# A change to a kernel

A Trainium2 kernel in raw Bass. Each change is traced through the code before it is run; then its result is given, and at the end why.

## The inputs

The reference program's inputs, by name, type and shape:

~~~text
x: float32 [32, 64, 512]
ctx_768: float32 [32, 512, 384]
mask_BxS2_bf1: bool [32, 512]
L0_xattn_Wq: float32 [512, 512]
L0_xattn_Wk: float32 [384, 512]
L0_xattn_Wv: float32 [384, 512]
L0_xattn_Wo: float32 [512, 512]
L0_attn_wq: float32 [512, 512]
L0_attn_wk: float32 [512, 512]
L0_attn_wv: float32 [512, 512]
L0_attn_wo: float32 [512, 512]
L0_ffn_w_router: float32 [512]
L0_ffn_W1: float32 [512, 2048]
L0_ffn_b1: float32 [2048]
L0_ffn_W2: float32 [2048, 512]
L0_ffn_b2: float32 [512]
~~~

## The kernel

This version passes the check below. Parts that the changes do not touch are left out, as marked.

~~~python
from contextlib import ExitStack
import numpy as np
import concourse.bass as bass
from concourse import mybir
F32 = mybir.dt.float32
F32R = mybir.dt.float32r
U8 = mybir.dt.uint8
ALU = mybir.AluOpType
ACT = mybir.ActivationFunctionType
AX_X = mybir.AxisListType.X
P = 128
HEADS = 16
BIG = 1.0e30
LN_EPS = 1e-5
# ... lines 15 to 24 left out
def perceiver_layer(nc, x, ctxT, mask, wq, wk, wv, wo, aq, ak, av, ao, router, w1, b1, w2, b2,
                    cos_tab, sin_tab, causal, same_in, before_in, fold_in, slot_in, out):
    B, SQ, D = x.shape
    _, C, SK = ctxT.shape
    HD = D // HEADS
    DT, CT, KT = D // P, C // P, SK // P
    G = B * SQ // P
    BPG = P // SQ
    CH = 4
    NCH = G // CH
    PAIRS = HEADS // 2
    SCALE = float(HD) ** -0.5
    xt = x.rearrange("b s d -> (b s) d").rearrange("(g p) d -> p g d", p=P)
    outt = out.rearrange("b s d -> (b s) d").rearrange("(g p) d -> p g d", p=P)
    stack = ExitStack()
    with stack:
# ... lines 41 to 45 left out
        psum = stack.enter_context(nc.psum_tensor("psum", [P, 8, 512], F32))
        bank = [psum[:, i, :] for i in range(8)]
# ... lines 48 to 51 left out
        tok = always("tok", [P, G, D], F32)
        ident = always("ident", [P, P], F32)
        epsb = always("epsb", [P, 1], F32)
        stats = always("stats", [P, CH, 6], F32)
        mv = always("mv", [P, CH, 2], F32)
        rstd, shift = always("rstd", [P, CH], F32), always("shift", [P, CH], F32)
        warms = always("warm", [P, 4], F32)
        warm = warms[:, 0:1]
# ... lines 60 to 62 left out
        base = always.at
        m = Map(nc, base)
        wk_h, wk_l = m("wk_h", [P, CT, D], F32R), m("wk_l", [P, CT, D], F32R)
        wv_h, wv_l = m("wv_h", [P, CT, D], F32R), m("wv_l", [P, CT, D], F32R)
        wo_at = m.at
        wo_h, wo_l = m("wo_h", [P, DT, D], F32R), m("wo_l", [P, DT, D], F32R)
# ... lines 69 to 71 left out
        wk_r, wv_r = m("wk_r", [P, CT, D], F32), m("wv_r", [P, CT, D], F32)
        wq_r = m("wq_r", [P, DT, D], F32)
        wq_h, wq_l = m("wq_h", [P, DT, D], F32R), m("wq_l", [P, DT, D], F32R)
        wo_r = m("wo_r", [P, DT, D], F32)
        xn = m("xn", [P, CH, D], F32)
        xnT_h, xnT_l = m("xnT_h", [P, DT, CH * P], F32R), m("xnT_l", [P, DT, CH * P], F32R)
        end1 = m.at
        s_w = [sem(f"p1_wq{k}") for k in range(DT)]
        s_wkv = [sem(f"p1_w{i}") for i in range(3)]
        s_x0 = [sem(f"p1_x0_{t}") for t in range(CH)]
        s_x = [sem(f"p1_x{i}") for i in range(NCH)]
        s_id = sem("p1_id")
        s_eps = sem("p1_eps")
        s_st, s_var, s_sd, s_rs, s_xn = sem("p1_st"), sem("p1_var"), sem("p1_sd"), sem("p1_rs"), sem("p1_xn")
        s_rc = sem("p1_rc")
        s_tr, s_hi, s_lo = sem("p1_tr"), sem("p1_hi"), sem("p1_lo")
        s_q, s_qm, s_qe = sem("p1_q"), sem("p1_qm"), sem("p1_qe")
        s_wh, s_wl = sem("p1_wh"), sem("p1_wl")
        s_pw = sem("p1_pw")
# ... lines 91 to 118 left out
        s_cx = sem("p2_cx")
# ... lines 120 to 140 left out
        def pe_item(pe, g, q, m, parts=range(CT)):
            kind, t, par = item_of(q, m)
            i = GPT * g + q
            y = ctx_b if par else ctx_a
            if 0 in parts:
                if q % HALVES and m == 0:
                    pe.wait_ge(s_cx, 2 * (BPG * g + q // HALVES + 2))
                if not (isinstance(i, int) and i < 0 and m < 2):
                    pe.wait_ge(s_KVe, 4 * i + 3 + m)
            for c in parts:
                if kind == "K":
                    ops = [(w[:, c, t * P:(t + 1) * P], y[:, e, c, :]) for w, e in ((wk_h, 0), (wk_l, 0), (wk_h, 1))]
                else:
                    ops = [(y[:, e, c, t * P:(t + 1) * P], w[:, c, :]) for w, e in ((wv_h, 0), (wv_l, 0), (wv_h, 1))]
                for n, (stat, mov) in enumerate(ops):
                    ins = pe.matmul(KV_bank[m % 2], stat, mov, start=(c == 0 and n == 0),
                                    stop=(c == CT - 1 and n == PRODUCTS - 1))
            if CT - 1 in parts:
                ins.then_inc(s_KV, 1)
# ... lines 160 to 174 left out
        def pe_values(pe, g, q, first, place=PV_bank):
# ... lines 176 to 190 left out
        def pe_turn(pe, g, q, r, first=False):
# ... lines 192 to 198 left out
        def pe_outputs(pe, g, place=Wo_bank):
            pe.wait_ge(s_Ol, GPT * g)
            pe.wait_ge(s_mx, 4 * GPT * g + 1 if place is Wo_bank else 4 * GPT * g)
# ... lines 202 to 206 left out
        def pe_group(pe, g, q, first=False, fill=None, filled=None):
# ... lines 208 to 231 left out
        def act_norm(act, g, q, r):
            s = 4 * (GPT * g + q) + r
            act.wait_ge(s_ri, s + 1)
            act.activation(prob[:, r, :], prob[:, r, :], ACT.Copy, scale=rinv[:, r:r + 1]).then_inc(s_pn, 1)
        def act_turn(act, g, q, r, first=False):
# ... lines 237 to 240 left out
            act.activation(PT[:, r, :, :].rearrange("p k n -> p (k n)"), T_bank, ACT.Copy).then_inc(s_Pt, 1)
# ... lines 242 to 245 left out
        def act_outputs(act, g, q, first=False, place=PV_bank):
# ... lines 247 to 250 left out
            act.activation(outputs_part(OT_h, q), place[:, 0:2 * SQ].rearrange("p (c n) -> p c n", c=2),
                           ACT.Copy).then_inc(s_Oh, 1)
        def act_group(act, g, q, first=False, fill=None):
# ... lines 254 to 278 left out
        def dve_inverse(dve, g, q, r):
            dve.wait_ge(s_ex, 4 * (GPT * g + q) + r + 1)
            dve.reciprocal(rinv[:, r:r + 1], rsum[:, r:r + 1]).then_inc(s_ri, 1)
        def dve_outputs(dve, g, q, place=PV_bank):
            dve.wait_ge(s_Oh, GPT * g + q)
            dve.tensor_tensor(outputs_part(OT_l, q), place[:, 0:2 * SQ].rearrange("p (c n) -> p c n", c=2),
                              outputs_part(OT_h, q).bitcast(F32), ALU.subtract).then_inc(s_Ol, 1)
# ... lines 286 to 293 left out
        def dve_group(dve, g, q, first=False, fill=None):
# ... lines 295 to 314 left out
        def dve_stats(dve, g):
            dve.wait_ge(s_x1, g + 1)
            settle(dve)
            dve.bn_stats(st1[:], tok[:, bass.ds(g - 1, 1), :].rearrange("p a n -> p (a n)")).then_inc(s3_st, 1)
            dve.wait_ge(s3_st, g)
            settle(dve)
            dve.bn_aggr(mv1[:, 0, :], st1[:]).then_inc(s3_ag, 1)
# ... lines 322 to 324 left out
        def shifts(dve, tiles, count):
            dve.wait_ge(s3_sd, count)
            dve.reciprocal(rs3[:, tiles], rs3[:, tiles]).then_inc(s3_rs, 1)
            dve.wait_ge(s3_rs, count)
            dve.scalar_tensor_tensor(out=sh3[:, tiles], in0=mv3[:, tiles, 0], scalar=-1.0, in1=rs3[:, tiles],
                                     op0=ALU.mult, op1=ALU.mult).then_inc(s3_cu, 1)
        def layer_norm(act, t):
            act.wait_ge(s3_cu, 1 if isinstance(t, int) and t < G - 2 else 2)
            act.activation(xn3[:], tok[:, bass.ds(t, 1), :].rearrange("p a n -> p (a n)"), ACT.Identity,
                           bias=sh3[:, bass.ds(t, 1)], scale=rs3[:, bass.ds(t, 1)]).then_inc(s3_xn, 1)
        def dve_slot(dve, g, j, first=False, last=False, tail=False, fill=None):
            s = g * SPT + j
            c = slice(j % 4, j % 4 + 1)
            x = j - 4
            if not tail:
# ... lines 340 to 347 left out
                if not (last and j - 1 + AHEAD >= SPT) and not (first and j == 0):
                    dve_kv(dve, g, j - 1 + AHEAD)
            if fill:
                fill()
            if j == 7 and not first:
                dve.wait_ge(s_Wo, g)
                dve.wait_ge(s_xr, g * 16)
                dve.tensor_tensor(tok[:, bass.ds(g - 1, 1), :], Wo_bank[:].rearrange("p (a n) -> p a n", a=1),
# ... lines 356 to 364 left out
            if not (first and j < 2) and not (tail and j > 1):
                dve.wait_ge(s_Th, s - 1)
                dve.tensor_tensor(pt_half(j - 2, True), T_bank[j % 2].rearrange("p (k n) -> p k n", k=KT),
                                  pt_half(j - 2, False).bitcast(F32), ALU.subtract).then_inc(s_Tl, 1)
# ... lines 369 to 371 left out
            dve.reciprocal(rinv[:, c], rsum[:, c]).then_inc(s_ri, 1)
            if j == 11 and not first:
                dve_stats(dve, g)
        def sp_context(sp, g, b, first):
            n = g * BPG + b
            if not (first and b == 0):
                sp.wait_ge(s_cx, n * 2)
            settle(sp)
            sp.dma_start(ctx_r[:], ctxT[bass.ds(n, 1), :, :].rearrange("a (t p) n -> p (a t) n", p=P))\
                .then_inc(s_raw, 16)
            if not first:
                sp.wait_ge(s_mb, n - 1)
            settle(sp)
            sp.dma_start(mask8[:, b % BPG, :], mask[bass.ds(n, 1), :].broadcast_to([P, SK])).then_inc(s_mraw[b % BPG], 16)
        def sp_tile(sp, g, first, last):
            if last:
                for i, r, w in ((1, kw_r, ak), (0, qw_r, aq), (2, vw_r, av)):
                    sp.dma_start(r[:], w.rearrange("(t p) n -> p t n", p=P)).then_inc(s3_w[i], 16)
            else:
                sp_context(sp, g, 2, False)
# ... lines 392 to 394 left out
            sp.dma_start(xres[:], xt[:, bass.ds(g, 1), :]).then_inc(s_xr, 16)
            if not last:
                sp_context(sp, g, 3, False)
        def pool_ctx(pool, g, b, first):
            n = g * BPG + b
            y = ctx_b if b % BPG else ctx_a
            pool.wait_ge(s_raw, n * 16 + 16)
            if not (first and b < 2):
                pool.wait_ge(s_KV, 2 * 4 * (n - 1))
            settle(pool)
            pool.tensor_scalar(y[:, 0], ctx_r[:], 1.0, None, ALU.mult).then_inc(s_cx, 1)
            pool.wait_ge(s_cx, n * 2 + 1)
            settle(pool)
            pool.tensor_tensor(y[:, 1], ctx_r[:], y[:, 0].bitcast(F32), ALU.subtract).then_inc(s_cx, 1)
        def pool_q(pool, g, b, first):
            n = g * BPG + b
            if not (first and b < 2):
                pool.wait_ge(s_S, HALVES * (n - 1))
            qt = tok[:, bass.ds(g + b // BPG, 1), :].rearrange("p a (n b q) -> p (a n) b q", n=DT, b=BPG)
            settle(pool)
            pool.tensor_copy(q_b[:, b % BPG], qt[:, :, b % BPG, :]).then_inc(s_qb, 1)
        def pool_mask(pool, g, b, first):
            n = g * BPG + b
            pool.wait_ge(s_mraw[b % BPG], (g + b // BPG) * 16 + 16)
            if not (first and b < 2):
                pool.wait_ge(s_mx, 8 * (n - 1))
            settle(pool)
            pool.tensor_scalar(mbias[:, b % BPG, :], mask8[:, b % BPG, :], -1.0, -BIG, ALU.add, ALU.mult).then_inc(s_mb, 1)
        def pool_split(pool, h, l, r, pieces=range(DT)):
            for k in pieces:
                pool.tensor_scalar(h[:, k], r[:, k], 1.0, None, ALU.mult).then_inc(s3_wp, 1)
        def pool_rest(pool, h, l, r, done):
            pool.wait_ge(s3_wp, done)
            for k in range(DT):
                pool.tensor_tensor(l[:, k], r[:, k], h[:, k].bitcast(F32), ALU.subtract).then_inc(s3_wp, 1)
        def pool_tile(pool, g, first=False, last=False):
            for b in range(1, 2 if last else 3):
                pool_ctx(pool, g, b, first)
                pool_mask(pool, g, b, first)
                pool_q(pool, g, b, first)
# ... lines 435 to 451 left out
        m = Map(nc, ctx_end)
        x3_h, x3_l = m("x3_h", [P, 2, DT, P], F32R), m("x3_l", [P, 2, DT, P], F32R)
        s3_w = [sem(f"p3_w{i}") for i in range(4)]
        s3_c = sem("p3_const")
# ... lines 456 to 643 stand in the diff
            for i in range(BPG):
                rows = slice(i * SQ, (i + 1) * SQ)
                sp.dma_start(rope[rows, 0, :], cos_tab).then_inc(s3_c, 16)
                sp.dma_start(rope[rows, 1, :], sin_tab).then_inc(s3_c, 16)
# ... lines 648 to 650 left out
        def pool_cross(pool):
            tiles(pool, lambda g, first, last: pool_tile(pool, g, first, last))
# ... lines 653 to 662 left out
        def pe_cross(pe):
# ... lines 664 to 666 left out
            def tile(g, first, last):
                for q in range(GPT - 1 if last else GPT):
                    if last and q == GPT - 2:
                        pe_group(pe, g, q, first, fill=first_tokens, filled=(s3_xl, 1))
                    else:
                        pe_group(pe, g, q, first)
            pe_item(pe, 0, -1, 2)
            pe_item(pe, 0, -1, 3)
# ... lines 675 to 696 left out
        def act_cross(act):
# ... lines 698 to 700 left out
            def tile(g, first, last):
                for q in range(GPT - 1 if last else GPT):
                    act_group(act, g, q, first, fill=first_tokens if last and q == GPT - 2 else None)
                    if last and q == 0:
                        act.wait_ge(s3_mv, G - 2)
                        act.activation(rs3[:, 0:G - 2], mv3[:, 0:G - 2, 1], ACT.Sqrt, bias=epsb[:]).then_inc(s3_sd, 1)
                        act.activation(warm, epsb[:], ACT.Exp)
                    if last and q == 1:
                        act.wait_ge(s_cx, 2 * B)
                        layer_norm(act, 0)
                    if last and q == 2:
# ... lines 712 to 716 left out
        def dve_cross(dve):
            def first_tokens():
                dve_x(dve, 0, 0, T_bank)
            def tile(g, first, last):
                for q in range(GPT - 1 if last else GPT):
                    fill = None
                    if last and q == 1:
                        fill = lambda: shifts(dve, slice(0, G - 2), 1)
                    if last and q == 2:
                        fill = first_tokens
                    dve_group(dve, g, q, first, fill)
# ... lines 728 to 760 left out
        same, before, fold = m("same", [P, P], F32), m("before", [P, SQ], F32), m("fold", [P, SQ], F32)
# ... lines 762 to 786 left out
        m = Map(nc, base)
# ... lines 788 to 918 left out
        def act_x(act, t, par, place):
            act.wait_ge(s3_XT, t + 1)
            at_least(act, s3_V, t - 1)
            act.activation(x3_h[:, par].rearrange("p n c -> p (n c)"), place, ACT.Copy).then_inc(s3_xh, 1)
        def act3(act, t, par):
# ... lines 924 to 943 left out
            if isinstance(t, int) and t == 0:
# ... lines 945 to 948 left out
                act.activation(rs3[:, G - 2:G], mv3[:, G - 2:G, 1], ACT.Sqrt, bias=epsb[:]).then_inc(s3_sd, 1)
# ... lines 950 to 961 left out
            if has(t - 1):
                at_least(act, s3_Wo, t - 2)
                act.wait_ge(s3_PV, t)
                src, high, _ = o_block(1 - par)
                copy(high, src).then_inc(s3_oa, 1)
# ... lines 967 to 1023 left out
        def dve_o(dve, tile, buf, first_bank=0):
            src, high, low = o_block(buf, first_bank)
            dve.wait_ge(s3_oa, tile + 1)
            dve.tensor_tensor(low, src, high.bitcast(F32), ALU.subtract).then_inc(s3_od, 1)
        def dve3(dve, t, par):
# ... lines 1029 to 1076 left out
            if has(t):
# ... lines 1078 to 1082 left out
                dve.reciprocal(rc3[:, 1, :], rc3[:, 0, :]).then_inc(s3_rc, 1)
        def pool3(pool, t, par):
# ... lines 1085 to 1096 left out
            if has(t):
# ... lines 1098 to 1100 left out
                pool.tensor_tensor(s_, s_, mx3[:].rearrange("p (u a) -> p u a", a=1).broadcast_to([P, HEADS, SQ]),
                                   ALU.subtract).then_inc(s3_su, 1)
                pool.wait_ge(s3_rc, t + 1)
                settle(pool)
                pool.tensor_tensor(s_, s_, rc3[:, 1, :].rearrange("p (u a) -> p u a", a=1)
                                   .broadcast_to([P, HEADS, SQ]), ALU.mult).then_inc(s3_pn, 1)
# ... lines 1107 to 1178 left out
        def split_high(act, n, e):
            act.wait_ge(s5_w[e], 32 * (n // DEEP + 1) if isinstance(n, int) else (n - e) * (32 // DEEP) + 32)
            at_least(act, s5_Y, n - DEEP + 1)
            act.activation(w_h[:, e], w_r[e][:], ACT.Copy).then_inc(s5_wh, 1)
        def split_low(pool, n, e):
            pool.wait_ge(s5_wh, n + 1)
            settle(pool)
            pool.tensor_tensor(w_l[:, e], w_r[e][:], w_h[:, e].bitcast(F32), ALU.subtract).then_inc(s5_wl, 1)
# ... lines 1187 to 1199 left out
        def dve_dot(dve, n):
            dve.wait_ge(s4_xn, n + 1)
            at_least(dve, s4_s, n - 1)
            dve.tensor_tensor_reduce(dots[n % 2][:], xn4[:, SLOT_OF[n // CH], n % CH, :], router_sb[:], 1.0, 0.0,
                                     ALU.mult, ALU.add, s_all[:, n:n + 1]).then_inc(s4_s, 1)
        def dve_diagonal(dve, c):
# ... lines 1206 to 1208 left out
            dve.tensor_tensor(dg[c % 2][:], fold[:].rearrange("p (a n) -> p a n", a=1).broadcast_to([P, CH, SQ]),
                              s_all[:, c * CH:(c + 1) * CH].rearrange("p (t a) -> p t a", a=1)
                              .broadcast_to([P, CH, SQ]), ALU.mult).then_inc(s4_dg, 1)
# ... lines 1212 to 1219 left out
        def dve_compare(dve, c, tiles):
            dve.wait_ge(s4_R, c + 1)
            for t in tiles:
                row, own = bank4(c, 0)[:, t * SQ:(t + 1) * SQ], s_all[:, c * CH + t:c * CH + t + 1]
                dve.scalar_tensor_tensor(out=junk[:, 2 * t, :], in0=row, scalar=own, in1=ones[:],
                                         op0=ALU.is_gt, op1=ALU.mult, accum_out=r1[:, CH * c + t:CH * c + t + 1]).then_inc(s4_eq, 1)
                dve.scalar_tensor_tensor(out=junk[:, 2 * t + 1, :], in0=row, scalar=own, in1=before[:],
                                         op0=ALU.is_equal, op1=ALU.mult, accum_out=r2[:, CH * c + t:CH * c + t + 1]).then_inc(s4_eq, 1)
        def dve_one_hot(dve, c, tiles):
# ... lines 1229 to 1231 left out
            for t in tiles:
                n = CH * c + t
                dve.tensor_scalar(oh[:, c % 2, t, :], slot_no[:, t % 2, :], r1[:, n:n + 1], r2[:, n:n + 1],
                                  ALU.subtract, ALU.is_equal).then_inc(s4_oh, 1)
        def dve_low(dve, c, h):
            dve.wait_ge(s4_gh, 2 * c + h + 1)
            at = slice((2 * c + h) * P, (2 * c + h + 1) * P)
            dve.tensor_tensor(xs_l[:, :, at], bank4(c, 1 + h).rearrange("p (k n) -> p k n", k=DT),
                              xs_h[:, :, at].bitcast(F32), ALU.subtract).then_inc(s4_gl, 1)
        def act_normalize(act, c, tiles=range(CH)):
            for t in tiles:
                n = CH * c + t
                act.activation(xn4[:, SLOT_OF[c], t, :], tok[:, n, :], ACT.Identity, bias=nmr[:, n:n + 1],
                               scale=rs3[:, n:n + 1]).then_inc(s4_xn, 1)
        def act_high(act, c, h):
            act.wait_ge(s4_G, 2 * c + h + 1)
            at = slice((2 * c + h) * P, (2 * c + h + 1) * P)
            act.activation(xs_h[:, :, at], bank4(c, 1 + h).rearrange("p (k n) -> p k n", k=DT),
                           ACT.Copy).then_inc(s4_gh, 1)
        def act_one_hots(act, c):
            act.wait_ge(s4_T, c + 1)
            act.activation(ohT[:, c * CH:(c + 1) * CH, :], bank4(c, 3).rearrange("p (k n) -> p k n", k=CH),
                           ACT.Copy).then_inc(s4_oc, 1)
# ... lines 1255 to 1261 left out
        def pe_gather(pe, c, h):
# ... lines 1263 to 1266 left out
            for k in range(DT):
                for e in range(2):
                    mine = slice(e * BPG * KEEP, (e + 1) * BPG * KEEP)
# ... lines 1270 to 1275 left out
        def pe_transpose(pe, c):
# ... lines 1277 to 1279 left out
            for t in range(CH):
                ins = pe.transpose(bank4(c, 3)[:, t * P:(t + 1) * P], oh[:, c % 2, t, :], ident[:])
            ins.then_inc(s4_T, 1)
        LAST = G - 1
        PAR = LAST % 2
        first_hidden = bank[4]
        def hidden_part(pe, place, e, cols):
            there = slice(cols.start % (4 * P), cols.start % (4 * P) + cols.stop - cols.start)
# ... lines 1288 to 1292 left out
        def pe_end(pe):
            pe.wait_ge(s3_aq, G)
            pe.wait_ge(s3_od, LAST - 1)
            for n in range(DT):
                ins = pe.transpose(bank[0][:, n * P:(n + 1) * P], q_r[:, n * P:(n + 1) * P], ident[:])
            ins.then_inc(s3_Tq, 1)
            pe.wait_ge(s3_ak, G)
            for n in range(DT):
                ins = pe.transpose(bank[3][:, n * P:(n + 1) * P], k_r[:, n * P:(n + 1) * P], ident[:])
# ... lines 1302 to 1330 left out
            hidden_part(pe, first_hidden, 0, slice(0, 2 * P))
# ... lines 1332 to 1339 left out
        def act_end(act):
            copy = lambda o, i: act.activation(o, i, ACT.Copy)
# ... lines 1342 to 1353 left out
            last = sm[:, PAR].rearrange("p a b c d -> p (a b c d)")
            act.activation(last, last, ACT.Exp).then_inc(s3_ex, 1)
            act.wait_ge(s3_PV, LAST)
            src, high, _ = o_block(1 - PAR)
            copy(high, src).then_inc(s3_oa, 1)
# ... lines 1359 to 1369 left out
            src, high, _ = o_block(PAR)
            copy(high, src).then_inc(s3_oa, 1)
# ... lines 1372 to 1376 left out
            act.activation(warm, epsb[:], ACT.Gelu_apprx_tanh)
        def dve_end(dve):
# ... lines 1379 to 1381 left out
            last = sm[:, PAR].rearrange("p n l b k -> p (n l b) k")
# ... lines 1383 to 1388 left out
            dve.tensor_reduce(mx3[:], last, AX_X, ALU.max).then_inc(s3_mx, 1)
# ... lines 1390 to 1394 left out
            dve.tensor_reduce(rc3[:, 0, :], last, AX_X, ALU.add).then_inc(s3_sm, 1)
            dve.wait_ge(s3_sm, G)
            dve.wait_ge(s3_pn, LAST)
            dve.reciprocal(rc3[:, 1, :], rc3[:, 0, :]).then_inc(s3_rc, 1)
# ... lines 1399 to 1408 left out
            last_stats(dve, LAST - 2)
            last_stats(dve, LAST - 1)
            add(LAST, bank[6])
            last_stats(dve, LAST)
# ... lines 1413 to 1418 stand in the diff
                sp.dma_start(same[:], same_in).then_inc(s4_c, 16)
                sp.dma_start(before[:], before_in).then_inc(s4_c, 16)
                sp.dma_start(fold[:], fold_in).then_inc(s4_c, 16)
                sp.dma_start(slot_no[:], slot_in).then_inc(s4_c, 16)
                sp.dma_start(b1_sb[:], b1).then_inc(s4_c, 16)
                sp.dma_start(b2_sb[:], b2.rearrange("(a n) -> a n", a=1).broadcast_to([P, D])).then_inc(s4_c, 16)
                sp.wait_ge(s3_XT, G)
                load(sp, 0, 0, 0)
                sp.wait_ge(s3_K, G)
                sp.wait_ge(s3_PV, G - 2)
                for f in range(1, DEEP):
                    load(sp, f, f, f)
                sp.wait_ge(s4_G, 2 * NCH // SC)
                def store(q):
                    if q == 0:
                        return
                    for t in range(G):
                        if t not in BY_ACT_QUEUE:
                            sp.wait_ge(s5_xp if by_act(t) else s5_x, updated(t))
                            sp.dma_start(outt[:, t, :], tok[:, t, :]).then_inc(s5_out, 16)
                    sp.wait_ge(s5_out, 16 * G)
# ... lines 1440 to 1445 stand in the diff
                steps(pool, pool3, G)
                def add(n, row):
                    pool.wait_ge(s4_xn, n + 1)
                    settle(pool)
                    t = tok[:, bass.ds(n, 1), :].rearrange("p a n -> p (a n)")
                    pool.tensor_tensor(t, t, xn4_rows[:, bass.ds(row, 1), :].rearrange("p a n -> p (a n)"),
                                       ALU.add).then_inc(s4_tk, 1)
                sums = {2: (0,), 3: (1, 2), FF - 3: (3,), FF - 2: (4, 5), FF - 1: (6, 7)}
                def split(f, n, e, q):
                    if isinstance(n, int) and n == 0:
                        return
                    if isinstance(n, int) and n == 1:
                        pool.wait_ge(s4_oh, 2 * CH)
                    if isinstance(n, int) and n == 2:
                        pool.wait_ge(s3_PV, G)
                    split_low(pool, n, e)
                    if q == 0 and not isinstance(n, int):
                        pool.wait_ge(s5_gl, n - 1)
                        add(n + CH, n)
                    if isinstance(n, int) and n in sums:
                        pool.wait_ge(s5_gl, n)
                        for t in sums[n]:
                            add(t, CH * SLOT_OF[t // CH] + t % CH)
                def finish(q):
                    if q < SC - 1:
                        return
                    for t in range(TPC * q, TPC * (q + 1)):
                        if by_act(t):
                            pool.wait_ge(s5_u, updated(t))
                            pool.tensor_tensor(tok[:, t, :], tok[:, t, :], hid[:, t % 2, :], ALU.add).then_inc(s5_xp, 1)
# ... lines 1476 to 1481 stand in the diff
                between = {0: lambda: (dve_scores(dve, 2), dve_deviations(dve, REST, 2)),
                           1: lambda: dve_rank(dve, 2),
                           3: lambda: (dve_low(dve, 2, 0), dve_low(dve, 2, 1)),
                           FF - 4: lambda: dve_scores(dve, 3),
                           FF - 3: lambda: dve_rank(dve, 3),
                           FF - 1: lambda: (dve_low(dve, 3, 0), dve_low(dve, 3, 1))}
                def weighted(q, tiles):
                    dve.wait_ge(s4_sg, 1)
                    dve.wait_ge(s4_tk, G)
                    for t in tiles:
# ... lines 1492 to 1494 left out
                        dve.scalar_tensor_tensor(out=tok[:, t, :], in0=sc_place(t, q), scalar=w_all[:, t:t + 1],
                                                 in1=tok[:, t, :], op0=ALU.mult, op1=ALU.add).then_inc(s5_x, 1)
                def split(f, n, e, q):
                    dve.wait_ge(s5_g, n + 1)
                    at_least(dve, s5_Y, n - 1)
                    e = e % 2
                    dve.tensor_copy(hid_h[:, e, :], hid[:, e, :]).then_inc(s5_gh, 1)
                    dve.wait_ge(s5_gh, n + 1)
                    dve.tensor_tensor(hid_l[:, e, :], hid[:, e, :], hid_h[:, e, :].bitcast(F32),
                                      ALU.subtract).then_inc(s5_gl, 1)
                    if isinstance(n, int) and n in between:
                        between[n]()
                    if q and isinstance(f, int) and 2 * f < TPC:
                        weighted(q - 1, pair_of(q - 1, f))
# ... lines 1509 to 1515 left out
                            dve.wait_ge(s5_Y, FF * (q + 1))
                        dve.tensor_tensor(y_sb[:, i, :], y_bank[i], b2_sb[:], ALU.add).then_inc(s5_y, 1)
                    if q == SC - 1:
                        weighted(q, range(TPC * q, TPC * (q + 1)))
# ... lines 1520 to 1525 stand in the diff
                def deviations():
                    act_deviations(act, REST)
                    act.activation(warms[:, 1:2], epsb[:], ACT.Gelu_apprx_tanh)
                def rest():
                    act.wait_ge(s4_nm, 3)
                    act_normalize(act, 3)
                def weights():
                    act.wait_ge(s4_s, G)
                    act.activation(w_all[:], s_all[:], ACT.Sigmoid).then_inc(s4_sg, 1)
                    act.activation(warms[:, 2:3], epsb[:], ACT.Gelu_apprx_tanh)
                between = {0: deviations, 1: rest,
                           3: lambda: (act_high(act, 2, 0), act_high(act, 2, 1), act_one_hots(act, 2)),
                           FF - 3: weights,
                           FF - 1: lambda: (act_high(act, 3, 0), act_high(act, 3, 1), act_one_hots(act, 3))}
                def gelu(f, n, e, q):
                    if not (isinstance(n, int) and (n == 0 or n >= SC * FF - EARLY)):
                        split_high(act, n + EARLY, (e + EARLY) % DEEP)
                    act.wait_ge(s5_H, n + 1)
                    at_least(act, s5_gl, n - 1)
                    place = first_hidden if isinstance(n, int) and n == 0 else h_bank[e % 2]
                    act.activation(hid[:, e % 2, :], place, ACT.Gelu_apprx_tanh,
                                   bias=b1_sb[:, bass.ds(f, 1)]).then_inc(s5_g, 1)
                    if isinstance(n, int) and n in between:
                        between[n]()
                def scale(q):
                    if q < SC - 1:
                        return
                    act.wait_ge(s5_gl, SC * FF)
                    for t in range(TPC * q, TPC * (q + 1)):
                        if by_act(t):
                            act.wait_ge(s5_Sc, t + 1)
                            act.activation(hid[:, t % 2, :], sc_place(t, q), ACT.Copy, scale=w_all[:, t:t + 1])\
                                .then_inc(s5_u, 1)
                    for t in BY_ACT_QUEUE:
                        act.wait_ge(s5_xp if by_act(t) else s5_x, updated(t))
                        act.dma_start(outt[:, t, :], tok[:, t, :]).then_inc(s5_out, 16)
# ... lines 1562 to 1567 stand in the diff
                between = {0: lambda: (pe.wait_ge(s4_oc, 2), pe.wait_ge(s3_x, G)),
                           1: lambda: pe_spread(pe, 2),
                           2: lambda: (pe_gather(pe, 2, 0), pe_gather(pe, 2, 1)),
# ... lines 1571 to 1573 left out
                def hidden(n, e, q):
                    pe.wait_ge(s5_wl, n + 1)
                    at_least(pe, s5_g, n - 1)
                    hidden_part(pe, h_bank[e % 2], e, slice(q * 4 * P, (q + 1) * 4 * P)).then_inc(s5_H, 1)
                def scatter(q, tiles):
                    pe.wait_ge(s4_oc, NCH)
                    for t in tiles:
                        pe.wait_ge(s5_y, 4 * q + t % TPC // 2 + 1)
                        at_least(pe, s5_x, t // 2 * 2 if q < SC - 1 else TPC * q)
                        rows = slice(t % 2 * (P // 2), (t % 2 + 1) * (P // 2))
                        pe.matmul(sc_place(t, q), ohT[rows, t, :], y_sb[rows, (t % TPC) // 2, :], start=True, stop=True,
                                  tile_position=(t % 2 * (P // 2), 0)).then_inc(s5_Sc, 1)
                def step(f, n, e, q):
                    if isinstance(f, int) and f == 0:
                        if q == 0:
                            pe.wait_ge(s4_gl, 2 * NCH // SC)
                            hidden_part(pe, first_hidden, 0, slice(2 * P, 4 * P)).then_inc(s5_H, 1)
                        else:
                            pe.wait_ge(s4_gl, 2 * NCH)
# ... lines 1593 to 1659 left out
~~~

## The check

Each version is built for the chip and then run in the instruction-level simulator with its race detector on. The run must end, and the outputs must be finite and agree with the reference within bounds. A version can fail by a data race, a semaphore race, a deadlock, NaN or inf, wrong values, a read of memory that it has not written, or a refusal by the build. The simulator fills memory that was never written with NaN and refuses most reads of bytes that still belong to an earlier tile.

## Change 1, to the kernel above

~~~diff
--- before.py
+++ after.py
@@ -456,188 +456,182 @@
         s3_wp, s3_wa, s3_wd = sem("p3_wp"), sem("p3_wa"), sem("p3_wd")
         s3_st, s3_ag, s3_mv = sem("p3_st"), sem("p3_ag"), sem("p3_mv")
         s3_sd, s3_rs, s3_cu, s3_xn = sem("p3_sd"), sem("p3_rs"), sem("p3_cu"), sem("p3_xn")
-        with nc.Block() as block:
-            @block.sync
-            def _(sp):
-                def weights(i, r, w):
-                    sp.dma_start(r[:], w.rearrange("(t p) n -> p t n", p=P)).then_inc(s_wkv[i], 16)
-                def tokens(c):
-                    sp.dma_start(tok[:, c * CH:(c + 1) * CH, :], xt[:, c * CH:(c + 1) * CH, :]).then_inc(s_x[c], 16)
+        def sp_start(sp):
+            def weights(i, r, w):
+                sp.dma_start(r[:], w.rearrange("(t p) n -> p t n", p=P)).then_inc(s_wkv[i], 16)
+            def tokens(c):
+                sp.dma_start(tok[:, c * CH:(c + 1) * CH, :], xt[:, c * CH:(c + 1) * CH, :]).then_inc(s_x[c], 16)
+            for t in range(CH):
+                sp.dma_start(tok[:, t, :], xt[:, t, :]).then_inc(s_x0[t], 16)
+            for k in range(DT):
+                sp.dma_start(wq_r[:, k, :], wq[k * P:(k + 1) * P, :]).then_inc(s_w[k], 16)
+            tokens(1)
+            weights(0, wk_r, wk)
+            weights(1, wv_r, wv)
+            tokens(2)
+            sp_context(sp, 0, 0, True)
+            tokens(3)
+            weights(2, wo_r, wo)
+            sp_context(sp, 0, 1, True)
+        def pool_start(pool):
+            pool.memset(ident[:], 0.0).then_inc(s_id, 1)
+            pool.memset(epsb[:], LN_EPS).then_inc(s_eps, 1)
+            pool.wait_ge(s_id, 1)
+            pool.affine_select(out=ident[:], in_=ident[:], compare_op=ALU.not_equal, fill=1.0, base=0,
+                               pattern=[[-1, P]], channel_multiplier=1).then_inc(s_id, 1)
+            def split(i, r, h, l):
+                pool.wait_ge(s_wkv[i], 16)
+                pool.tensor_scalar(h[:], r[:], 1.0, None, ALU.mult).then_inc(s_pw, 1)
+                pool.wait_ge(s_pw, 2 * i + 1)
+                pool.tensor_tensor(l[:], r[:], h[:].bitcast(F32), ALU.subtract).then_inc(s_pw, 1)
+                pool.wait_ge(s_pw, 2 * i + 2)
+            for k in range(DT):
+                pool.wait_ge(s_wh, k + 1)
+                pool.tensor_tensor(wq_l[:, k, :], wq_r[:, k, :], wq_h[:, k, :].bitcast(F32),
+                                   ALU.subtract).then_inc(s_wl, 1)
+                pool.wait_ge(s_wl, k + 1)
+            split(0, wk_r, wk_h, wk_l)
+            split(1, wv_r, wv_h, wv_l)
+            pool_ctx(pool, 0, 0, True)
+            pool.wait_ge(s_cx, 2)
+            pool_mask(pool, 0, 0, True)
+            split(2, wo_r, wo_h, wo_l)
+            pool.wait_ge(s_qe, DT)
+            pool_q(pool, 0, 0, True)
+        def dve_start(dve):
+            def statistics(n):
+                c, t = n // CH, n % CH
+                dve.wait_ge(s_x[c] if c else s_x0[t], 16)
+                dve.bn_stats(stats[:, t, :], tok[:, n, :]).then_inc(s_st, 1)
+            def variances(first, last):
+                for n in range(first, last):
+                    dve.wait_ge(s_st, n + 1)
+                    if n >= CH:
+                        dve.wait_ge(s_rs, n // CH + 1)
+                    dve.bn_aggr(mv[:, n % CH, :], stats[:, n % CH, :]).then_inc(s_var, 1)
+            def factors(i, t):
+                dve.wait_ge(s_sd, i + 1)
+                factor = rstd if i < 2 else bank[0]
+                if i >= 2:
+                    dve.reciprocal(factor[:, t], rstd[:, t])
+                dve.reciprocal(rstd[:, t], rstd[:, t]).then_inc(s_rc, 1)
+                dve.wait_ge(s_rc, i + 1)
+                dve.scalar_tensor_tensor(out=shift[:, t], in0=mv[:, t, 0], scalar=-1.0, in1=factor[:, t],
+                                         op0=ALU.mult, op1=ALU.mult).then_inc(s_rs, 1)
+            def low(c, k):
+                dve.wait_ge(s_hi, DT * c + k + 1)
+                dve.tensor_tensor(xnT_l[:, k, :], bank[k][:], xnT_h[:, k, :].bitcast(F32),
+                                  ALU.subtract).then_inc(s_lo, 1)
+            statistics(0)
+            statistics(1)
+            variances(0, 2)
+            statistics(2)
+            factors(0, slice(0, 2))
+            statistics(3)
+            variances(2, 4)
+            factors(1, slice(2, 4))
+            for c in range(NCH):
+                low(c, 0)
+                if c >= 1:
+                    low(c, 1)
+                if c + 1 < NCH:
+                    for n in range(CH * (c + 1), CH * (c + 2)):
+                        statistics(n)
+                    if c == 0:
+                        low(c, 1)
+                    variances(CH * (c + 1), CH * (c + 2))
+                    factors(c + 2, slice(0, CH))
+                low(c, 2)
+                low(c, 3)
+        def act_start(act):
+            def deviation(i, last, t):
+                act.wait_ge(s_var, last)
+                act.activation(rstd[:, t], mv[:, t, 1], ACT.Sqrt, bias=epsb[:]).then_inc(s_sd, 1)
+            def normalize(i, first, last):
+                act.wait_ge(s_rs, i + 1)
+                if first >= CH:
+                    act.wait_ge(s_tr, DT * (first // CH))
+                for n in range(first, last):
+                    t = n % CH
+                    act.activation(xn[:, t, :], tok[:, n, :], ACT.Identity, bias=shift[:, t:t + 1],
+                                   scale=rstd[:, t:t + 1]).then_inc(s_xn, 1)
+            def high(c, k):
+                act.wait_ge(s_tr, DT * c + k + 1)
+                if c >= 1:
+                    if k < DT - 1:
+                        act.wait_ge(s_q, (DT - 1) * (c - 1) + k + 1)
+                    else:
+                        act.wait_ge(s_qm, DT * c)
+                act.activation(xnT_h[:, k, :], bank[k][:], ACT.Copy).then_inc(s_hi, 1)
+            def weight(k):
+                act.wait_ge(s_w[k], 16)
+                act.activation(wq_h[:, k, :], wq_r[:, k, :], ACT.Copy).then_inc(s_wh, 1)
+            act.wait_ge(s_eps, 1)
+            act.activation(warm, epsb[:], ACT.Sqrt, bias=epsb[:])
+            deviation(0, 2, slice(0, 2))
+            normalize(0, 0, 2)
+            deviation(1, 4, slice(2, 4))
+            weight(0)
+            normalize(1, 2, 4)
+            weight(1)
+            for k in range(DT):
+                high(0, k)
+            weight(2)
+            weight(3)
+            for c in range(NCH):
+                if c + 1 < NCH:
+                    deviation(c + 2, CH * (c + 2), slice(0, CH))
+                    normalize(c + 2, CH * (c + 1), CH * (c + 2))
+                    high(c + 1, 0)
+                    high(c + 1, 1)
+                for mt in range(DT):
+                    act.wait_ge(s_qm, DT * c + mt + 1)
+                    act.activation(
+                        tok[:, c * CH:(c + 1) * CH, mt * P:(mt + 1) * P],
+                        bank[4 + mt][:].rearrange("p (t n) -> p t n", t=CH), ACT.Copy,
+                        scale=-SCALE).then_inc(s_qe, 1)
+                if c + 1 < NCH:
+                    high(c + 1, 2)
+                    high(c + 1, 3)
+            act.wait_ge(s_qe, DT * NCH)
+        def pe_start(pe):
+            def transpose(c, k):
+                pe.wait_ge(s_xn, CH * (c + 1))
+                if c >= 1:
+                    pe.wait_ge(s_lo, DT * (c - 1) + k + 1)
                 for t in range(CH):
-                    sp.dma_start(tok[:, t, :], xt[:, t, :]).then_inc(s_x0[t], 16)
+                    ins = pe.transpose(bank[k][:, t * P:(t + 1) * P], xn[:, t, k * P:(k + 1) * P], ident[:])
+                ins.then_inc(s_tr, 1)
+            pe.wait_ge(s_id, 2)
+            for t in range(CH):
+                pe.wait_ge(s_xn, t + 1)
                 for k in range(DT):
-                    sp.dma_start(wq_r[:, k, :], wq[k * P:(k + 1) * P, :]).then_inc(s_w[k], 16)
-                tokens(1)
-                weights(0, wk_r, wk)
-                weights(1, wv_r, wv)
-                tokens(2)
-                sp_context(sp, 0, 0, True)
-                tokens(3)
-                weights(2, wo_r, wo)
-                sp_context(sp, 0, 1, True)
-            @block.gpsimd
-            def _(pool):
-                pool.memset(ident[:], 0.0).then_inc(s_id, 1)
-                pool.memset(epsb[:], LN_EPS).then_inc(s_eps, 1)
-                pool.wait_ge(s_id, 1)
-                pool.affine_select(out=ident[:], in_=ident[:], compare_op=ALU.not_equal, fill=1.0, base=0,
-                                   pattern=[[-1, P]], channel_multiplier=1).then_inc(s_id, 1)
-                def split(i, r, h, l):
-                    pool.wait_ge(s_wkv[i], 16)
-                    pool.tensor_scalar(h[:], r[:], 1.0, None, ALU.mult).then_inc(s_pw, 1)
-                    pool.wait_ge(s_pw, 2 * i + 1)
-                    pool.tensor_tensor(l[:], r[:], h[:].bitcast(F32), ALU.subtract).then_inc(s_pw, 1)
-                    pool.wait_ge(s_pw, 2 * i + 2)
+                    ins = pe.transpose(bank[k][:, t * P:(t + 1) * P], xn[:, t, k * P:(k + 1) * P], ident[:])
+                    if t == CH - 1:
+                        ins.then_inc(s_tr, 1)
+            for c in range(NCH):
                 for k in range(DT):
-                    pool.wait_ge(s_wh, k + 1)
-                    pool.tensor_tensor(wq_l[:, k, :], wq_r[:, k, :], wq_h[:, k, :].bitcast(F32),
-                                       ALU.subtract).then_inc(s_wl, 1)
-                    pool.wait_ge(s_wl, k + 1)
-                split(0, wk_r, wk_h, wk_l)
-                split(1, wv_r, wv_h, wv_l)
-                pool_ctx(pool, 0, 0, True)
-                pool.wait_ge(s_cx, 2)
-                pool_mask(pool, 0, 0, True)
-                split(2, wo_r, wo_h, wo_l)
-                pool.wait_ge(s_qe, DT)
-                pool_q(pool, 0, 0, True)
-            @block.vector
-            def _(dve):
-                def statistics(n):
-                    c, t = n // CH, n % CH
-                    dve.wait_ge(s_x[c] if c else s_x0[t], 16)
-                    dve.bn_stats(stats[:, t, :], tok[:, n, :]).then_inc(s_st, 1)
-                def variances(first, last):
-                    for n in range(first, last):
-                        dve.wait_ge(s_st, n + 1)
-                        if n >= CH:
-                            dve.wait_ge(s_rs, n // CH + 1)
-                        dve.bn_aggr(mv[:, n % CH, :], stats[:, n % CH, :]).then_inc(s_var, 1)
-                def factors(i, t):
-                    dve.wait_ge(s_sd, i + 1)
-                    factor = rstd if i < 2 else bank[0]
-                    if i >= 2:
-                        dve.reciprocal(factor[:, t], rstd[:, t])
-                    dve.reciprocal(rstd[:, t], rstd[:, t]).then_inc(s_rc, 1)
-                    dve.wait_ge(s_rc, i + 1)
-                    dve.scalar_tensor_tensor(out=shift[:, t], in0=mv[:, t, 0], scalar=-1.0, in1=factor[:, t],
-                                             op0=ALU.mult, op1=ALU.mult).then_inc(s_rs, 1)
-                def low(c, k):
-                    dve.wait_ge(s_hi, DT * c + k + 1)
-                    dve.tensor_tensor(xnT_l[:, k, :], bank[k][:], xnT_h[:, k, :].bitcast(F32),
-                                      ALU.subtract).then_inc(s_lo, 1)
-                statistics(0)
-                statistics(1)
-                variances(0, 2)
-                statistics(2)
-                factors(0, slice(0, 2))
-                statistics(3)
-                variances(2, 4)
-                factors(1, slice(2, 4))
-                for c in range(NCH):
-                    low(c, 0)
-                    if c >= 1:
-                        low(c, 1)
-                    if c + 1 < NCH:
-                        for n in range(CH * (c + 1), CH * (c + 2)):
-                            statistics(n)
-                        if c == 0:
-                            low(c, 1)
-                        variances(CH * (c + 1), CH * (c + 2))
-                        factors(c + 2, slice(0, CH))
-                    low(c, 2)
-                    low(c, 3)
-            @block.scalar
-            def _(act):
-                def deviation(i, last, t):
-                    act.wait_ge(s_var, last)
-                    act.activation(rstd[:, t], mv[:, t, 1], ACT.Sqrt, bias=epsb[:]).then_inc(s_sd, 1)
-                def normalize(i, first, last):
-                    act.wait_ge(s_rs, i + 1)
-                    if first >= CH:
-                        act.wait_ge(s_tr, DT * (first // CH))
-                    for n in range(first, last):
-                        t = n % CH
-                        act.activation(xn[:, t, :], tok[:, n, :], ACT.Identity, bias=shift[:, t:t + 1],
-                                       scale=rstd[:, t:t + 1]).then_inc(s_xn, 1)
-                def high(c, k):
-                    act.wait_ge(s_tr, DT * c + k + 1)
-                    if c >= 1:
-                        if k < DT - 1:
-                            act.wait_ge(s_q, (DT - 1) * (c - 1) + k + 1)
-                        else:
-                            act.wait_ge(s_qm, DT * c)
-                    act.activation(xnT_h[:, k, :], bank[k][:], ACT.Copy).then_inc(s_hi, 1)
-                def weight(k):
-                    act.wait_ge(s_w[k], 16)
-                    act.activation(wq_h[:, k, :], wq_r[:, k, :], ACT.Copy).then_inc(s_wh, 1)
-                act.wait_ge(s_eps, 1)
-                act.activation(warm, epsb[:], ACT.Sqrt, bias=epsb[:])
-                deviation(0, 2, slice(0, 2))
-                normalize(0, 0, 2)
-                deviation(1, 4, slice(2, 4))
-                weight(0)
-                normalize(1, 2, 4)
-                weight(1)
-                for k in range(DT):
-                    high(0, k)
-                weight(2)
-                weight(3)
-                for c in range(NCH):
-                    if c + 1 < NCH:
-                        deviation(c + 2, CH * (c + 2), slice(0, CH))
-                        normalize(c + 2, CH * (c + 1), CH * (c + 2))
-                        high(c + 1, 0)
-                        high(c + 1, 1)
+                    if c == 0:
+                        pe.wait_ge(s_wl, k + 1)
+                    pe.wait_ge(s_lo, DT * c + k + 1)
                     for mt in range(DT):
-                        act.wait_ge(s_qm, DT * c + mt + 1)
-                        act.activation(
-                            tok[:, c * CH:(c + 1) * CH, mt * P:(mt + 1) * P],
-                            bank[4 + mt][:].rearrange("p (t n) -> p t n", t=CH), ACT.Copy,
-                            scale=-SCALE).then_inc(s_qe, 1)
-                    if c + 1 < NCH:
-                        high(c + 1, 2)
-                        high(c + 1, 3)
-                act.wait_ge(s_qe, DT * NCH)
-            @block.tensor
-            def _(pe):
-                def transpose(c, k):
-                    pe.wait_ge(s_xn, CH * (c + 1))
-                    if c >= 1:
-                        pe.wait_ge(s_lo, DT * (c - 1) + k + 1)
-                    for t in range(CH):
-                        ins = pe.transpose(bank[k][:, t * P:(t + 1) * P], xn[:, t, k * P:(k + 1) * P], ident[:])
-                    ins.then_inc(s_tr, 1)
-                pe.wait_ge(s_id, 2)
-                for t in range(CH):
-                    pe.wait_ge(s_xn, t + 1)
-                    for k in range(DT):
-                        ins = pe.transpose(bank[k][:, t * P:(t + 1) * P], xn[:, t, k * P:(k + 1) * P], ident[:])
-                        if t == CH - 1:
-                            ins.then_inc(s_tr, 1)
-                for c in range(NCH):
-                    for k in range(DT):
-                        if c == 0:
-                            pe.wait_ge(s_wl, k + 1)
-                        pe.wait_ge(s_lo, DT * c + k + 1)
-                        for mt in range(DT):
-                            if c >= 1 and k == 0:
-                                pe.wait_ge(s_qe, DT * (c - 1) + mt + 1)
-                            for w, y in ((wq_h, xnT_h), (wq_h, xnT_l), (wq_l, xnT_h)):
-                                ins = pe.matmul(bank[4 + mt][:], w[:, k, mt * P:(mt + 1) * P], y[:, k, :],
-                                                start=(k == 0 and w is wq_h and y is xnT_h),
-                                                stop=(k == DT - 1 and w is wq_l))
-                            if k == DT - 1:
-                                ins.then_inc(s_qm, 1)
-                        if k < DT - 1:
-                            ins.then_inc(s_q, 1)
-                        if c + 1 < NCH and k >= 1:
-                            transpose(c + 1, k - 1)
-                    if c + 1 < NCH:
-                        transpose(c + 1, DT - 1)
-                pe.wait_ge(s_pw, 4)
-                pe_item(pe, 0, -1, 0)
-                pe_item(pe, 0, -1, 1)
+                        if c >= 1 and k == 0:
+                            pe.wait_ge(s_qe, DT * (c - 1) + mt + 1)
+                        for w, y in ((wq_h, xnT_h), (wq_h, xnT_l), (wq_l, xnT_h)):
+                            ins = pe.matmul(bank[4 + mt][:], w[:, k, mt * P:(mt + 1) * P], y[:, k, :],
+                                            start=(k == 0 and w is wq_h and y is xnT_h),
+                                            stop=(k == DT - 1 and w is wq_l))
+                        if k == DT - 1:
+                            ins.then_inc(s_qm, 1)
+                    if k < DT - 1:
+                        ins.then_inc(s_q, 1)
+                    if c + 1 < NCH and k >= 1:
+                        transpose(c + 1, k - 1)
+                if c + 1 < NCH:
+                    transpose(c + 1, DT - 1)
+            pe.wait_ge(s_pw, 4)
+            pe_item(pe, 0, -1, 0)
+            pe_item(pe, 0, -1, 1)
         def sp_cross(sp):
             tiles(sp, lambda g, first, last: sp_tile(sp, g, first, last))
             sp.wait_ge(s_cx, 2 * B)
@@ -1413,6 +1407,7 @@
         with nc.Block() as block:
             @block.sync
             def _(sp):
+                sp_start(sp)
                 sp_cross(sp)
                 sp.dma_start(router_sb[:], router.rearrange("(a n) -> a n", a=1).broadcast_to([P, D]))\
                     .then_inc(s4_c, 16)
@@ -1440,6 +1435,7 @@
                 ffn_tiles(sp, lambda f, n, e, q: None if isinstance(n, int) and n < DEEP else load(sp, f, n, e), store)
             @block.gpsimd
             def _(pool):
+                pool_start(pool)
                 pool_cross(pool)
                 pool.memset(ones[:], 1.0).then_inc(s4_on, 1)
                 pool3(pool, -1, 1)
@@ -1476,6 +1472,7 @@
                 ffn_tiles(pool, split, finish)
             @block.vector
             def _(dve):
+                dve_start(dve)
                 dve_cross(dve)
                 steps(dve, dve3, G - 1)
                 dve_end(dve)
@@ -1520,6 +1517,7 @@
                 ffn_tiles(dve, split, update)
             @block.scalar
             def _(act):
+                act_start(act)
                 act_cross(act)
                 steps(act, act3, G - 1)
                 act_end(act)
@@ -1562,6 +1560,7 @@
                 ffn_tiles(act, gelu, scale)
             @block.tensor
             def _(pe):
+                pe_start(pe)
                 pe_cross(pe)
                 steps(pe, pe3, G - 1)
                 pe_end(pe)
~~~

### Trace

1. Diff hunks, in order.
 - Hunk 1: the five bodies of the first `nc.Block()` become `sp_start`, `pool_start`, `dve_start`, `act_start` and `pe_start`, and the block around them is deleted. The bodies use `tok`, `wq_*`, `wk_*`, `wv_*`, `wo_*`, `xn`, `xnT_*`, `ident`, `epsb`, `ctx_r`, `mask8`, banks 0 to 7, and the `s_*` semaphores of phase 1.
 - Hunks 2 to 6: each engine's body in the second block first calls its `*_start`, then its `*_cross`.
 - No wait, increment, operand, shape or address changes. What disappears is the boundary between two blocks, with whatever ordering it gave.

2. Are the moved bodies the same? `sp_start` issues four token tiles, four `wq` slices, `tokens(1)`, `wk`, `wv`, `tokens(2)`, context 0, `tokens(3)`, `wo`, context 1, as before. `pool_start` keeps `split(0)`, `split(1)`, `pool_ctx(0,0)`, the mask, `split(2)` and `pool_q(0,0)`. The DVE, ACT and PE bodies match line for line. Inner names such as `split`, `weights` and `transpose` are now local to functions, so the later `def split` in the FFN part does not replace them. `sp_context`, `pool_ctx`, `pe_item` and `s_cx` are defined before the calls. No name breaks.

3. Can the merged queues deadlock? `sp_start` ends with context 1, n = 1, which waits `s_cx >= 2`. Pool gives that in `pool_ctx(0,0)`, which waits `s_raw >= 16` from context 0, issued earlier. Pool then waits `s_wkv[2]`, also issued before context 1. `pool_q` waits `s_qe >= 4`, which ACT gives after chunk 0. Nothing in a start part waits for a cross part, and each engine runs its start part first. There is no new cycle.

4. First trip of PE across the seam. `pe_start` ends with `pe_item(pe, 0, -1, 0)` and item 1. For m = 0, with HALVES at 2, `q % HALVES` is 1 and the wait is `s_cx >= 2 * (0 - 1 + 2)` = 2, so `ctx_a` is complete. `s_pw >= 4` covers `wk` and `wv`. Then `pe_cross` runs item 2: i = -1, so the wait is `s_KVe >= -4 + 3 + 2` = 1, and item 3 waits 2. The KV banks are reused only after their evacuation. These waits did not depend on the boundary.

5. Does PE overwrite banks 4 to 7 while ACT still evacuates q of the last chunk? With G = 16 and NCH = 4 (chunks 0 to 3 are named in `dve_scores(dve, 3)`), ACT reads `bank[4 + mt]` under `s_qm >= 13..16` and ends with `act.wait_ge(s_qe, DT * NCH)`, that is 16. ACT's cross work is issued only after that. If the KV evacuation comes from ACT, or from DVE behind ACT, then item 2's `s_KVe >= 1` carries this order to PE. The code that increments `s_KVe` is left out. Items 0 and 1 stood before the seam in the passing version too, so their bank choice is unchanged.

6. Do the lower banks carry a leftover access? Banks 0 to 3 are last read by DVE in `low(3, k)`, which increments `s_lo` to 13..16. PE waits `s_lo >= DT * 3 + k + 1` before its last matmuls, so it passes 16 before `pe_item`. The scratch use `factor = bank[0]` with i = 4 comes before `low(2, 2)` in DVE's c = 2 trip. It is in front of `low(3, 0)` as well, so nothing of it reaches past the seam.

7. ACT writing cross buffers over phase 1 memory: what is settled when `act_cross` begins? `s_qe >= 16` follows `s_qm >= 16`, which follows every PE read of `wq_h`, `wq_l`, `xnT_h`, `xnT_l` and, through `s_tr`, `xn`. DVE's `s_lo` increments are inside that chain. Therefore ACT is behind all of PE's and DVE's first part. Among what is not in the chain is Pool's `split(2)` on `wo_r` (`s_pw` 5 and 6). The chain includes Pool's `wk` and `wv` splits only once PE's items arrive, since PE waits `s_pw >= 4`. `wk_r` and `wv_r` stand after the held weights, so early K and V halves placed there would be behind `s_KV`. The addresses of those halves are left out.

8. `wo_h` and `wo_l`: who orders them before the output matmul? PE waits only `s_pw >= 4`. Pool does `pool.wait_ge(s_pw, 6)` and then issues `pool_q`, which increments `s_qb`. A PE wait for `s_qb >= 1` ahead of the scores would carry it. Lines 192 to 198 are left out. The printed output path also depends on `s_mx` and `s_Ol`. `s_mx` belongs to masked scores, which need `q_b`.

9. Pool runs ahead: `pool_tile(0)` starts once `s_qe >= 4`. `pool_ctx(0,1)` waits `s_raw >= 32`, skips the `s_KV` wait because first and b < 2, and writes `ctx_b`. PE and ACT may still be in chunks 1 to 3. This is harmless only if `ctx_b` does not lie over `xn`, `xnT_*`, `wq_h` or `wq_l`. Its address is left out. `ctx_a` and `ctx_r` already had to be clear of `xn`, `xnT_*`, `wq_h` and `wq_l`, and the name `ctx_end` suggests one region for them, but this is not proof.

10. Pool's later q copies: `pool_q(0,1)` reads tile 0 and `pool_q(0,2)` reads tile 1, both in chunk 0, covered by `s_qe >= 4`. Tile 4 is first read at n = 8, behind `s_S >= 14`. By then scores have needed ACT's cross work, which follows `s_qe` 16. Chunk 1 to 3 reads are ordered by that chain.

11. SP runs ahead: `sp_context(sp, 0, 2, False)` waits `s_cx >= 4`, so `ctx_r` has been read twice, and `s_mb >= 1`, so mask slot 0 has been read. The increments of `s_raw` cannot mix: context 1 must land before `s_cx` reaches 4. Then `xres` is written with `s_xr`. `s_cx >= 4` implies Pool's `s_pw` 6 and `s_qe` 4, but not the end of chunk 3. The place of `xres` and lines 392 to 394 are left out. If it lay over `xn` or `xnT_*`, nothing printed would order it, which would be a race.

12. Same-memory check on `tok`: DVE's first residual write is for tile g - 1 under `s_Wo >= g`. It comes after PE's output and so after ACT's q writes. `sp_start` token loads are each read under `s_x` or `s_x0` before ACT overwrites them.

13. Weighing. The queues cannot lock and no value changes. PE, ACT and DVE appear ordered across the seam through `s_qe` 16 and the K/V evacuation. The real risk is the early writes of `ctx_b` and `xres` beside chunks 1 to 3. Their placement is unseen, and a collision would be a data race met first. The riskiest access with a visible closing line is ACT's first cross write, closed by `act.wait_ge(s_qe, DT * NCH)`. No printed line shows an overlap, so the forecast leans to a pass, with the data race as the main alternative.

Verdict before the run: it passes the check (chance of passing: 57 in 100).

### Result

The version failed with a data race.

~~~text
PsumBankConflict: PSUM bank conflict (core 0): PE WRITE(psum) and the earlier Activation READ(psum) both use PSUM bank 4, partitions 0-31, and nothing orders them: the earlier instruction is Activation instruction #55 and engine PE is only synchronized with Activation instructions through #54.
Prior Instruction I-2498 : ACT Activation wait:S[p1_qm]>=13 out=[dt.float32@tok_49_set+6144:[[8192, 128], [512, 4], [1, 128]]] in=[dt.float32@psum_set+2048:[[4096, 128], [1, 512]], 0, -0.1767766952966369, 0] func=ActivationFunctionType.Copy  update:S[p1_qe]++1
Current Instruction I-3838 :  PE Matmult wait:S[p2_KVe]>=2 out=[dt.float32@psum_set+2048:[[4096, 64], [1, 512]]] in=[dt.float32@K_79_set:[[2048, 32], [1, 512]], dt.float32@q_b_92_set:[[512, 32], [1, 64]]] start_tensor_calc=True stop_tensor_calc=True tile_size=(32, 64) tile_position=(0, 0) 
~~~

## Trying a fix

The message pairs an ACT read with a later PE write in bank 4: both name psum offset 2048, which is 4 * 512. The ACT copy waits for `p1_qm` 13 and writes tok at 6144 = 12 * 512, so it is `act_start`'s evacuation for c = 3, mt = 0, Activation instruction #55. The PE matmul reads K and `q_b`, so it is a score, and waits for `s_KVe` 2. PE is ordered only through #54, so neither that count nor `q_b`, ready after `s_qe` 4, carries ACT's last copies. The deleted first `nc.Block()` did. Banks 5 to 7 have the same gap in mt = 1 to 3. PE must wait for all DT * NCH = 16 `s_qe` increments. The end of `pe_start` suffices: items 0 and 1 already overlapped those copies before the change.

~~~diff
--- before.py
+++ after.py
@@ -633,4 +633,5 @@
             pe_item(pe, 0, -1, 0)
             pe_item(pe, 0, -1, 1)
+            pe.wait_ge(s_qe, DT * NCH)
         def sp_cross(sp):
             tiles(sp, lambda g, first, last: sp_tile(sp, g, first, last))
~~~

The sixteenth `s_qe` follows ACT's four copies of chunk 3, so every later PE write to banks 4 to 7 is ordered after them. PE has already issued the matmuls that give `s_qm` 16, and nothing in `act_start` needs PE's cross part, so the wait cannot lock. The remaining risk is a hidden overlap in SBUF: `ctx_b`, `xres` or a K/V buffer over phase 1 memory, for instance `wo_r`, whose split is outside this count. A pass is more likely than not. Chance of passing: 76 in 100.

The patched version passed the check.

The run confirms that the wait orders PE's later writes behind ACT's last copies; the patched version was not run on a chip. It cures the fault. It gives up the overlap of those copies with PE's cross work, items 2 and 3 included. "Banks 5 to 7 have the same gap" guesses at left-out lines: no printed line shows which cross writes use them. Items 2 and 3 write `KV_bank[m % 2]`, the same places as items 0 and 1, which never waited for those copies, so the wait could also stand directly after `pe_item(pe, 0, -1, 3)`.

## Why change 1 failed

In one PSUM bank and 32-partition quadrant, a write by one engine must be ordered after another engine's earlier read: by a wait on the writer's queue, by a chain that reaches it, or by a barrier. The end of the first `nc.Block()` gave that order. The Trainium skill's page "PSUM — Partial Sum Buffer" says that a TensorE write beside a ScalarE read in one bank and quadrant raises `PSUM_COLLISION` and spoils data, so a run on a chip could end in that error or with wrong values; favourable timing may hide it.

The trace in hindsight. Step 5 asked the right question about banks 4 to 7 and left it on a condition: "If the KV evacuation comes from ACT, or from DVE behind ACT". Step 13 then counted it as closed: "PE, ACT and DVE appear ordered across the seam". No printed line bears out the second branch: `dve_start` has no wait on `s_qe`, and its last waits are on `s_hi`, met before ACT's chunk 3 evacuations. The call `dve_kv(dve, ...)` in `dve_slot` pointed to DVE as the likely evacuator.

Step 7 placed ACT behind PE and DVE, which is the opposite of the order that a PE overwrite needs. Its "all of PE's and DVE's first part" was also too wide: `s_qm` 16 comes before `pe_item(pe, 0, -1, 0)` and `pe_item(pe, 0, -1, 1)`, so ACT's wait does not cover those two items. Step 13's closing line, `act.wait_ge(s_qe, DT * NCH)`, has the same direction.

The possible races of steps 9 and 11, on `ctx_b` and `xres`, are unchanged by a wait on PE alone for the first writes, and the patched version passed, so the check found no race there.

To carry over. When two blocks are merged, take each PSUM bank and quadrant that one engine uses before the seam and another uses after it, and find a wait on the second engine's own queue, or a chain reaching it, that covers the first engine's last use; a wait on the first engine's queue holds back only that engine.
